# A change to a kernel

A Trainium2 kernel in raw Bass. Each change is traced through the code before it is run; then its result is given, and at the end why.

## The inputs

From the reference program:

~~~python
kernel_name = 'mk_xattn_ffn_d1_seqx_r4_39b0d5'
~~~

The reference program's inputs, by name, type and shape:

~~~text
x: float32 [2, 1024, 256]
ctx_1024: float32 [2, 64, 256]
fside_BxS2_0: float32 [2, 64]
L0_xattn_in_proj_weight: float32 [768, 256]
L0_xattn_in_proj_bias: float32 [768]
L0_xattn_out_proj_weight: float32 [256, 256]
L0_xattn_out_proj_bias: float32 [256]
L0_ffn_gate_w: float32 [8, 256]
L0_ffn_expert_bias: float32 [8]
L0_ffn_w1: float32 [8, 256, 704]
L0_ffn_w2: float32 [8, 704, 256]
L0_ffn_w3: float32 [8, 256, 704]
~~~

## The kernel

This version passes the check below. Parts that the changes do not touch are left out, as marked.

~~~python
from contextlib import ExitStack
import concourse.bass as bass
from concourse import mybir
ALU = mybir.AluOpType
ACT = mybir.ActivationFunctionType
F32 = mybir.dt.float32
F16 = mybir.dt.float16
I32 = mybir.dt.int32
AX = mybir.AxisListType
P = 128
LN_EPS = 1e-5
TINY = 1.2e-38
def xattn_moe(nc, x, ctx_in, abundance, w_in, b_in, w_out, b_out, gate_w, expert_bias, w1, w2, w3, out):
    B, N, D = x.shape
    S2 = ctx_in.shape[1]
    HD = 16
    H = D // HD
    E, _, F = w1.shape
    KD = D // P
    KF = (F + P - 1) // P
    FL = F - (KF - 1) * P
    UT = N // P
    T = B * UT
    TOK = B * N
    SL = H * S2
    HS = SL // 2
    TOPK = 2
    J = (TOK * TOPK + E * (P - 1)) // P
    NOUT = HD + 1
    W13 = KD * F
    W2H = KF // 2 * D
    HALF = W13 + W2H
    WE = 2 * HALF
    FH = F // 2
    XR = D + E
    assert B == 2 and KD == 2 and E == 8 and UT == 8 and KF == 6 and FL == P // 2
    with ExitStack() as stack:
# ... lines 38 to 45 left out
        w_hi = sb("w_hi", [P, E * WE], F16)
        w_lo = sb("w_lo", [P, E * WE], F16)
        ARENA = T * D + B * KD * SL
        arena = sb("arena", [P, ARENA])
        stage = [[sb(f"stage_w13_{i}", [P, W13]) for i in range(2)], [sb(f"stage_w2_{i}", [P, W2H]) for i in range(2)]]
# ... lines 51 to 59 left out
        take = Region(arena)
# ... lines 61 to 64 left out
        qT_hi, qT_lo = ([take(2 * P, F16) for _ in range(2)] for _ in range(2))
        take = Region(w_hi[:, (E - 1) * WE:E * WE].bitcast(F32))
        prob = [take(SL) for _ in range(2)]
        take = Region(w_lo[:, (E - 1) * WE:E * WE].bitcast(F32))
        probT = [take(SL) for _ in range(2)]
        xn = [sb(f"xn{i}", [P, D]) for i in range(2)]
        xn2 = [sb(f"xn2{i}", [P, D]) for i in range(2)]
        take = Region(arena)
        oneh_b = take(T * TOPK * P, F16).rearrange("p (n s) -> p n s", s=P)
        oneh_a = take(T * TOPK * J).rearrange("p (n j) -> p n j", j=J)
        val_a = take(T * TOPK * (J + 1), F16).rearrange("p (n j) -> p n j", j=J + 1)
        count_w = take(E * T).rearrange("p (e t) -> p e t", e=E)
        assert take.at <= T * D
        take = Region(arena, T * D)
# ... lines 79 to 81 left out
        tile_cmp = take(J * E).rearrange("p (j e) -> p j e", j=J)
        r_small = [take(T * E).rearrange("p (t e) -> p t e", t=T) for _ in range(5)]
        tile_oh = take(J * E).rearrange("p (j e) -> p j e", j=J)
        ee_w = take(E * E).rearrange("p (e f) -> p e f", e=E)
        n_tiles, first_tile, last_tile = take(E), take(E), take(E)
        tile_exp, slot_tok, slot_pad = take(J), take(J), take(J)
        tile_off, idx_get, idx_put = (take(J).bitcast(I32) for _ in range(3))
        pos_k, pos_b, pos_a = (take(T * TOPK).rearrange("p (t k) -> p t k", k=TOPK) for _ in range(3))
        t_max, t_sum = take(T), take(T)
        pos_i = take(T * TOPK).bitcast(I32).rearrange("p (t k) -> p t k", k=TOPK)
        silu_warm = take(1)
# ... lines 93 to 103 stand in the diff
        assert take.at <= T * D + T * E * E + 2 * T * TOPK * E + J * E
        score_w = sb("score_w", [P, E])
        slot_score = [sb(f"slot_score{i}", [P, 1]) for i in range(2)]
        get_now = [sb(f"get_now{i}", [P, 1], I32) for i in range(2)]
# ... lines 108 to 126 left out
        take = Region(w_hi[:, 3 * WE:(E - 1) * WE].bitcast(F32))
# ... lines 128 to 141 left out
        take = Region(w_lo[:, 3 * WE:(E - 1) * WE].bitcast(F32))
# ... lines 143 to 167 left out
        xn2T = sb("xn2T", [P, KD * P])
        logits = sb("logits", [P, T, E])
        sel16 = sb("sel16", [P, T, E], F16)
        bank = [stack.enter_context(nc.psum_tensor(f"bank{i}", [P, 512], F32)) for i in range(2)]
# ... lines 172 to 180 stand in the diff
            ln1_stats ln1_mv ln1_rstd ln1_rstd_b xn_ready xt_ps xt_hi xt_lo q_ps q_hi_s q_lo_s s_ps smax ssub p_exp pt_ps pt_sb
# ... lines 182 to 188 stand in the diff
        xn2_st = [s["xn2_st0"], s["xn2_st1"]]
        x2_st = [s["x2_st0"], s["x2_st1"]]
        gathered = [s["gat0"], s["gat1"]]
        def back(u, par, k):
            return u + (par - k) // 2, (par - k) % 2
        def attention_steps(eng, step):
            for t in range(6):
                step(t // 2, t % 2, t)
            with eng.Fori(3, UT - 1) as u:
# ... lines 198 to 204 left out
        PIECES = [(0, g, kind, g) for g in range(2) for kind in range(2)]
        AHEAD = len(PIECES)
        at_step = []
        for t in range(STEPS):
            at_step.append([len(PIECES)])
            PIECES.append((*STEP_HALVES[t // 2], t % 2, 0))
            if t - t % 2 in BESIDE:
                at_step[t].append(len(PIECES))
                PIECES.append((*BESIDE[t - t % 2], t % 2, 1))
        LATE = len(PIECES)
        PIECES += [(E - 1, g, kind, 1 - g) for g in range(2) for kind in range(2)]
        assert len({p[:3] for p in PIECES}) == len(PIECES) == 4 * E
        def loop_piece(u, par):
            return 2 * u + par + (at_step[6][0] - 6)
        def rank(n):
            same = [m for m in range(n) if PIECES[m][2:] == PIECES[n][2:]]
            return len(same), same[-1] if same else None
        def piece_columns(n):
            e, g, kind, _ = PIECES[n]
            at = e * WE + g * HALF + kind * W13
            return slice(at, at + (W13, W2H)[kind])
        def loop_columns(u, par):
            return bass.ds((u - 1) * WE + par * W13, (W13, W2H)[par])
        def here(t, lag):
            return t is None or 0 <= t - lag < T
# ... lines 230 to 239 stand in the diff
        def rsqrt(eng, r, v, ve, w, w2, chain, base):
            n = [0]
            def go(ins):
                n[0] += 1
                ins.then_inc(s[chain], 1)
                eng.wait_ge(s[chain], base + n[0])
            def scalar_op(*operands):
                if not isinstance(base, int):
                    carry(eng)
                go(eng.tensor_scalar(*operands))
            scalar_op(ve, v, LN_EPS, None, ALU.add)
            scalar_op(r.bitcast(I32), ve.bitcast(I32), -0.5, float(0x5F3759DF), ALU.mult, ALU.add)
            go(eng.tensor_tensor(w, r, r, ALU.mult))
            go(eng.tensor_tensor(w, w, ve, ALU.mult))
            scalar_op(w2, w, 0.375, -1.25, ALU.mult, ALU.add)
            go(eng.tensor_tensor(w2, w2, w, ALU.mult))
            scalar_op(w2, w2, 1.875, None, ALU.add)
            go(eng.tensor_tensor(r, r, w2, ALU.mult))
            go(eng.tensor_tensor(w, r, r, ALU.mult))
            go(eng.tensor_tensor(w, w, ve, ALU.mult))
            scalar_op(w2, w, -0.5, 1.5, ALU.mult, ALU.add)
            go(eng.tensor_tensor(r, r, w2, ALU.mult))
            assert n[0] == RSQRT_OPS
        def v_bank(b):
            return bk7[:, 0:D] if b == 0 else pt_ps2[:, 512:512 + D]
        assert J % 2 == 1
        block = stack.enter_context(nc.Block())
        @block.sync
        def _(sp):
            sp.dma_start(ctx_n, ctx_in.rearrange("b s d -> (b s) d")).then_inc(s["ctx_load"], 16)
            w_in_v = w_in.rearrange("(r p) d -> p r d", p=P)
            sp.dma_start(prep[:, 2:6, :], w_in_v[:, 2:6, :]).then_inc(s["wkv_load"], 16)
            sp.dma_start(prep[:, 0:2, :], w_in_v[:, 0:2, :]).then_inc(s["wq_load"], 16)
            sp.dma_start(wo_n, w_out.rearrange("(r p) d -> p r d", p=P)).then_inc(s["wo_load"], 16)
            sp.wait_ge(s["wkv_load"], 16)
            for b in range(B):
                sp.dma_start(xs[:, b:T:2, :], x[b].rearrange("(u p) d -> p u d", p=P)).then_inc(s[f"x_load{b}"], 16)
            def load(n, kind=None, expert=None):
                if kind is None:
                    e, g, kind, buf = PIECES[n]
                    if rank(n)[0]:
                        sp.wait_ge(s["whi"], rank(n)[1] + 1)
                        sp.wait_ge(s["wlo"], rank(n)[1] + 1)
                else:
                    e, g, buf = bass.ds(expert, 1), 0, 0
                    sp.wait_ge(s["whi"], n - 1)
                    sp.wait_ge(s["wlo"], n - 1)
                dst, loaded = stage[kind][buf], w_loads[kind][buf]
                if kind == 0:
                    src = (w1, w3)[g][e]
                    src = src.rearrange("(k p) f -> p k f", p=P) if expert is None else src.rearrange("e (k p) f -> p (e k) f", p=P)
                    sp.dma_start(dst.rearrange("p (k f) -> p k f", k=KD), src).then_inc(loaded, 16)
                    return
                src = w2[e] if expert is None else w2[e].rearrange("e f d -> (e f) d")
                c0 = g * KF // 2 * P
                full = KF // 2 - 1
                sp.dma_start(dst[:, 0:full * D].rearrange("p (c d) -> p c d", c=full),
                             src[c0:c0 + full * P, :].rearrange("(c p) d -> p c d", p=P)).then_inc(loaded, 16)
                c0 += full * P
                for r in range(2):
                    rows = c0 + r * FL if g == 0 else c0
                    sp.dma_start(dst[r * FL:(r + 1) * FL, full * D:W2H], src[rows:rows + FL, :]).then_inc(loaded, 16)
            for n in range(AHEAD):
                load(n)
            sp.wait_ge(s["consts"], N_CONST_EARLY)
            sp.dma_start(acc[TOK:TOK + P, :], zero_rows).then_inc(s["zero_st"], 16)
            load(AHEAD)
            def step(u, par, t):
                if t is None:
                    load(loop_piece(u, par) + 1, 1 - par, u + par - 1)
                if t == T - 2:
                    load(at_step[t][1])
                if t is not None and t + 1 < STEPS:
                    for n in at_step[t + 1]:
# ... lines 314 to 317 left out
                if here(t, 2):
                    bu, bt = u - 1, 2 * u + par - 2
                    if t is None:
                        acc_d = acc_v[par, bass.ds(bu, 1)].rearrange("u p d -> p (u d)")
                        x_s = xs[:, bass.ds(bt, 1), :].rearrange("p u d -> p (u d)")
                    else:
                        acc_d, x_s = acc_v[par, bu], xs[:, bt, :]
                    sp.wait_ge(s["x2_ready"], bt + 1)
                    sp.dma_start(acc_d, x_s).then_inc(x2_st[par], 16)
                if here(t, 3):
# ... lines 328 to 333 left out
                    sp.wait_ge(s["xn2_ready"], bt + 1)
                    sp.dma_start(tab_d, xn2[bp][:, :]).then_inc(xn2_st[bp], 16)
# ... lines 336 to 338 left out
            sp.wait_ge(s["scores_in"], 2)
# ... lines 340 to 342 left out
            sp.wait_ge(s["put_done"], 16 * J)
            sp.dma_start(out.rearrange("b n d -> (b n) d"), acc[0:TOK, :]).then_inc(s["copied"], 16)
            sp.wait_ge(s["copied"], 16)
        @block.gpsimd
        def _(pool):
# ... lines 348 to 361 left out
            const(pool.affine_select(out=head_mask[:, :], in_=head_mask[:, :], compare_op=ALU.is_ge, fill=0.0,
                                     base=0, pattern=[[-HD, 8]], channel_multiplier=1))
            const(pool.affine_select(out=head_mask[:, :], in_=head_mask[:, :], compare_op=ALU.is_ge, fill=0.0,
                                     base=HD - 1, pattern=[[HD, 8]], channel_multiplier=-1))
            const(pool.memset(key_diag[:, :], 0.0))
            for half in range(2):
                const(pool.affine_select(out=key_diag[:, :], in_=key_diag[:, :], compare_op=ALU.not_equal, fill=1.0,
                                         base=-half * S2, pattern=[[-1, S2]], channel_multiplier=1))
# ... lines 370 to 376 left out
            for c in range(2):
                for dst, src in ((kb_hi, kT_hi), (kb_lo, kT_lo)):
                    pool.tensor_tensor(dst[:, c, 1, :].rearrange("p (h s) -> p h s", h=8),
                                       src[:, c, 1:2, :].broadcast_to([P, 8, S2]),
                                       head_mask[:, :, None].broadcast_to([P, 8, S2]), ALU.mult).then_inc(s["kb_pool"], 1)
            const(pool.iota(iota_p[:, :], pattern=[[1, P]], base=0, channel_multiplier=0,
                            allow_small_or_imprecise_dtypes=True))
            const(pool.iota(pad_row[:, :], pattern=[[0, 1]], base=TOK + 1, channel_multiplier=1,
                            allow_small_or_imprecise_dtypes=True))
            for b in range(B):
                const(pool.iota(tok_id[:, b:T:2], pattern=[[P, UT]], base=b * N + 1, channel_multiplier=1,
                                allow_small_or_imprecise_dtypes=True))
            const(pool.memset(lower[:, :, :], 1.0))
            const(pool.affine_select(out=lower[:, :, :], in_=lower[:, :, :], compare_op=ALU.is_gt, fill=0.0, base=0,
                                     pattern=[[1, E], [-1, E]], channel_multiplier=0))
            const(pool.memset(tie[:, :, :], -TINY))
            const(pool.affine_select(out=tie[:, :, :], in_=tie[:, :, :], compare_op=ALU.is_gt, fill=0.0, base=0,
                                     pattern=[[1, E], [-1, E]], channel_multiplier=0))
            const(pool.iota(tile_edge[:, :, :], pattern=[[0, E], [P, T]], base=0, channel_multiplier=0,
                            allow_small_or_imprecise_dtypes=True))
            assert n_c[0] == N_CONST
            pool.wait_ge(s["bias_parts"], 1)
            for b in range(B):
                pool.tensor_tensor(beta[:, b, :].rearrange("p (h s) -> p h s", h=H),
                                   bias16[:, b * H:(b + 1) * H, None].broadcast_to([P, H, S2]),
                                   key_diag[:, None, :].broadcast_to([P, H, S2]), ALU.mult).then_inc(s["beta_s"], 1)
            def weights_low(number, staged, cols):
                pool.wait_ge(s["whi"], number + 1)
                pool.tensor_tensor(w_lo[:, cols], staged[:, :], w_hi[:, cols], ALU.subtract).then_inc(s["wlo"], 1)
            def piece_low(n):
                kind, buf = PIECES[n][2:]
                weights_low(n, stage[kind][buf], piece_columns(n))
            for n in range(AHEAD):
                piece_low(n)
            def step(u, par, t):
                tt = 2 * u + par
                if t == 1:
                    pool.wait_ge(s["ln1_mv"], T)
                    rsqrt(pool, rs_all[:, FIRST:T], mv_all[:, FIRST:T, 1], rsw1[:, 0:REST],
                          rsw1[:, REST:2 * REST], rsw1[:, 2 * REST:3 * REST], "ln1_rstd_b", 0)
                if here(t, 3):
                    bt = tt - 3
                    pool.wait_ge(s["ln2_mv"], bt + 1)
                    rsqrt(pool, rs2[:, :], mv2[:, 1:2], rsw2[:, 0:1], rsw2[:, 1:2], rsw2[:, 2:3], "ln2_rstd",
                          bt * RSQRT_OPS)
                if t is None:
                    weights_low(loop_piece(u, par), stage[par][0], loop_columns(u, par))
                else:
                    for n in at_step[t]:
                        piece_low(n)
            attention_steps(pool, step)
            pool.wait_ge(s["o_ps"], T)
            for n in range(LATE, len(PIECES)):
# ... lines 430 to 436 left out
            def gather(j, par, dyn):
                col = bass.ds(j, 1) if dyn else slice(j, j + 1)
                pool.tensor_copy(get_now[par][:, :], idx_get[:, col]).then_inc(s["get_idx"], 1)
                pool.wait_ge(s["get_idx"], j + 1)
                carry(pool)
                pool.indirect_dma_start(out=gx[par], out_offset=None, in_=table[:, :],
                                        in_offset=bass.IndirectOffsetOnAxis(ap=get_now[par][:, 0:1], axis=0))\
                    .then_inc(gathered[par], 16)
# ... lines 445 to 456 stand in the diff
                    pool.tensor_copy(put_now[q][:, :], idx_put[:, col]).then_inc(s["put_idx"], 1)
                    pool.wait_ge(s["put_idx"], j)
                    pool.wait_ge(s["y_ready"], j)
                    if not static or j >= 2:
                        pool.wait_ge(s["put_done"], 16 * (j - 1))
                    carry(pool)
                    pool.indirect_dma_start(out=acc[:, :],
                                            out_offset=bass.IndirectOffsetOnAxis(ap=put_now[q][:, 0:1], axis=0),
                                            in_=y_sb[q], in_offset=None, compute_op=ALU.add)\
                        .then_inc(s["put_done"], 16)
            expert_steps(pool, step)
        @block.scalar
        def _(act):
# ... lines 470 to 472 left out
            act.dma_start(gate_n[:, :], gate_w).then_inc(s["row_loads"], 16)
            act.dma_start(bv_row[:, :], b_in[2 * D:3 * D].rearrange("(a n) -> a n", a=1)).then_inc(s["row_loads"], 16)
            act.dma_start(bo_all[:, :], b_out.rearrange("(a n) -> a n", a=1).broadcast_to([P, D]))\
                .then_inc(s["bo_load"], 16)
            act.dma_start(ebias[:, :], expert_bias.rearrange("(a n) -> a n", a=1).broadcast_to([P, E]))\
                .then_inc(s["eb_load"], 16)
            def weights_high(cols, count, kind, buf):
                loads = 16 if kind == 0 else 48
                act.wait_ge(w_loads[kind][buf], loads * (count + 1))
                act.activation(w_hi[:, cols], stage[kind][buf][:, :], ACT.Copy).then_inc(s["whi"], 1)
            def piece_high(n):
                weights_high(piece_columns(n), rank(n)[0], *PIECES[n][2:])
            act.wait_ge(s["ab_floor"], 1)
            act.activation(ab_log[:, :], ab_log[:, :], ACT.Ln).then_inc(s["ab_log_s"], 1)
            act.wait_ge(s["wkT_ps"], 1)
            act.activation(wkT, sc_ps[0][:, 0:KD * D].rearrange("p (k n) -> p k n", k=KD), ACT.Copy).then_inc(s["wkT_sb"], 1)
            act.wait_ge(s["wvT_ps"], 1)
            act.activation(wvT, sc_ps[0][:, 512:512 + KD * D].rearrange("p (k n) -> p k n", k=KD), ACT.Copy)\
                .then_inc(s["wvT_sb"], 1)
            act.wait_ge(s["wqT_ps"], 1)
            act.activation(wq_hi, sc_ps[0][:, 0:KD * D].rearrange("p (k n) -> p k n", k=KD), ACT.Copy)\
                .then_inc(s["wq_hi_s"], 1)
            act.wait_ge(s["woT_ps"], 1)
            act.activation(woT[:, :, :], pt_ps2[:, 0:2 * D].rearrange("p (k n) -> p k n", k=2), ACT.Copy)\
                .then_inc(s["woT_sb"], 1)
            for b in range(B):
                act.wait_ge(s["v_ps"], b + 1)
                act.wait_ge(s["ab_mask_s"], 1)
                for r in range(2):
                    rows = slice(r * S2, (r + 1) * S2)
                    act.activation(v_blk[rows, b, :, r * NOUT:r * NOUT + HD],
                                   v_bank(b)[rows, :].rearrange("p (j r d) -> p j r d", j=8, r=2)[:, :, r, :], ACT.Identity,
                                   scale=ab_mask[rows, b:b + 1]).then_inc(s["v_sb"], 1)
                    act.activation(v_blk[rows, b, :, r * NOUT + HD:(r + 1) * NOUT],
                                   ab_mask[rows, b:b + 1, None].broadcast_to([S2, 8, 1]), ACT.Copy).then_inc(s["v_sb"], 1)
            def tokens_high(tt):
                act.wait_ge(s["xt_ps"], tt + 1)
                if not isinstance(tt, int) or tt >= 1:
                    act.wait_ge(s["q_ps"], tt)
                act.activation(xT_hi, bk6[:, 0:KD * P], ACT.Copy).then_inc(s["xt_hi"], 1)
            def queries_high(tt, par):
                act.wait_ge(s["q_ps"], tt + 1)
                if not isinstance(tt, int) or tt >= 2:
                    act.wait_ge(s["s_ps"], 2 * (tt - 1))
                act.activation(qT_hi[par], bk7[:, 0:2 * P], ACT.Copy).then_inc(s["q_hi_s"], 1)
# ... lines 518 to 521 left out
            def step(u, par, t):
# ... lines 523 to 534 left out
                if here(t, 4):
                    bt = tt - 4
                    act.wait_ge(s["x2t_ps"], bt + 1)
                    if t is None or bt >= 1:
                        act.wait_ge(s["logit_ps"], bt)
                    act.activation(xn2T[:, :], pt_ps2[:, 0:KD * P], ACT.Copy).then_inc(s["x2t_sb"], 1)
                if t is None:
                    weights_high(loop_columns(u, par), rank(at_step[6][0])[0] + u - 3, par, 0)
                elif t < T:
                    piece_high(at_step[t][0])
                if here(t, 2):
                    bt = tt - 2
                    act.wait_ge(s["ot_ps"], bt + 1)
                    if t is None or bt >= 1:
                        act.wait_ge(s["attn_ps"], bt)
                    act.activation(oT[:, :], bk6[:, KD * P:2 * KD * P], ACT.Copy).then_inc(s["ot_sb"], 1)
                if here(t, -1):
                    queries_high(tt + 1, 1 - par)
                if here(t, 1):
                    bt = tt - 1
                    for c in range(2):
                        act.wait_ge(s["pt_ps"], 2 * bt + c + 1)
                        act.activation(probT[1 - par][:, c * HS:(c + 1) * HS], pt_ps2[:, c * HS:(c + 1) * HS], ACT.Copy)\
                            .then_inc(s["pt_sb"], 1)
                if t is not None:
                    for n in at_step[t][t < T:]:
                        piece_high(n)
            attention_steps(act, step)
            act.wait_ge(s["pt_ps"], 2 * T)
            piece_high(LATE)
            act.wait_ge(s["exp_in"], 2)
            act.activation(r_small[1][:, EARLY:T, :], r_small[1][:, EARLY:T, :], ACT.Exp).then_inc(s["exp_out"], 1)
# ... lines 567 to 592 stand in the diff
            def link(ins):
                n_d[0] += 1
                ins.then_inc(s["prep_dve"], 1)
                dve.wait_ge(s["prep_dve"], n_d[0])
            n_d = [0]
            dve.wait_ge(s["cols_ps"], 1)
            dve.tensor_copy(cols6, pt_ps2[:, 0:6]).then_inc(s["cols_sb"], 1)
# ... lines 600 to 603 left out
            for c in range(2):
                dve.tensor_scalar(bq_blk[:, c, :], head_mask[:, :], bias_qk[:, c:c + 1], None, ALU.mult)\
                    .then_inc(s["bq_s"], 1)
            dve.wait_ge(s["ctxT_ps"], 1)
            for k in range(KD):
                dve.tensor_copy(ctxD[:, k],
                                bk6[:, k * P:(k + 1) * P].rearrange("p (b s) -> p b s", b=B)[:, :, None, :]
                                .broadcast_to([P, B, 2, S2])).then_inc(s["ctx_sb"], 1)
            dve.wait_ge(s["gT_ps"], 1)
            dve.tensor_copy(gateT[:, :, :], bk7[:, 0:KD * E].rearrange("p (k e) -> p k e", k=KD)).then_inc(s["gT_sb"], 1)
            for c in range(2):
                dve.wait_ge(s["kT_ps"], c + 1)
                dve.tensor_scalar(kT[:, c].rearrange("p b r s -> p (b r s)"), sc_ps[1][:, c * 512:c * 512 + B * P],
                                  bias_qk[:, 2 + c:3 + c], HD ** -0.5, ALU.add, ALU.mult).then_inc(s["kT_sb"], 1)
# ... lines 618 to 620 left out
            dve.tensor_tensor(kT_lo, kT[:, :, :, 0, :], kT_hi, ALU.subtract).then_inc(s["kT16"], 1)
            dve.wait_ge(s["kT16"], 2)
            for c in range(2):
                for dst, src in ((kb_hi, kT_hi), (kb_lo, kT_lo)):
                    dve.tensor_tensor(dst[:, c, 0, :].rearrange("p (h s) -> p h s", h=8),
                                      src[:, c, 0:1, :].broadcast_to([P, 8, S2]),
                                      head_mask[:, :, None].broadcast_to([P, 8, S2]), ALU.mult).then_inc(s["kb_dve"], 1)
# ... lines 628 to 655 left out
            def ln1(t, tt, par):
                at = slice(tt, tt + 1) if t is not None else bass.ds(tt, 1)
# ... lines 658 to 679 left out
            def gate_shift(a, b):
                dve.wait_ge(s["logit_sb"], b)
                rlink(dve.tensor_reduce(t_max[:, a:b], logits[:, a:b, :], AX.X, ALU.max))
                dve.tensor_tensor(ex[:, a:b, :], logits[:, a:b, :], t_max[:, a:b, None].broadcast_to([P, b - a, E]),
                                  ALU.subtract).then_inc(s["exp_in"], 1)
            def gate_scores(a, b, group):
# ... lines 686 to 688 left out
                dve.tensor_tensor(score[:, a:b, :], ex[:, a:b, :], t_sum[:, a:b, None].broadcast_to([P, b - a, E]),
                                  ALU.mult).then_inc(s["scores_in"], 1)
# ... lines 691 to 704 left out
            def step(u, par, t):
# ... lines 706 to 731 left out
                if here(t, 2):
# ... lines 733 to 736 left out
                    dve.tensor_tensor(o_sb[:, :].rearrange("p (h n) -> p h n", h=H), ov[:, :, 0:HD],
                                      o_inv[:, :, None].broadcast_to([P, H, HD]), ALU.mult).then_inc(s["o_norm"], 1)
# ... lines 739 to 746 left out
                if here(t, 0):
# ... lines 748 to 751 left out
                    dve.tensor_tensor(prob[par].rearrange("p (h n) -> p h n", h=H), sv,
                                      top[:, :, None].broadcast_to([P, H, S2]), ALU.subtract).then_inc(s["ssub"], 1)
# ... lines 754 to 771 left out
                if here(t, 4):
# ... lines 773 to 777 left out
                    dve.tensor_copy(lo, bk6[:, 0:E]).then_inc(s["logit_sb"], 1)
                if t == T + 1:
                    gate_shift(0, EARLY)
                if here(t, 2):
# ... lines 782 to 784 left out
                    dve.tensor_tensor(xt, bk6[:, KD * P:2 * KD * P], xt, ALU.add).then_inc(s["x2_ready"], 1)
# ... lines 786 to 819 left out
            def one_hot_b(i):
                nn = slice(i * NP // 2, (i + 1) * NP // 2)
                dve.tensor_tensor(oneh_b[:, nn, :], iota_p[:, None, :].broadcast_to([P, NP // 2, P]),
                                  pb[:, nn, None].broadcast_to([P, NP // 2, P]), ALU.is_equal).then_inc(s["oneh_ready"], 1)
            rlink(dve.tensor_tensor(oneh_a, iota_p[:, None, 0:J].broadcast_to([P, NP, J]),
                                    pa[:, :, None].broadcast_to([P, NP, J]), ALU.is_equal))
            dve.tensor_tensor(val_a[:, :, 0:J].rearrange("p (t k) j -> p t k j", k=TOPK),
                              oneh_a.rearrange("p (t k) j -> p t k j", k=TOPK),
                              tok_id[:, :, None, None].broadcast_to([P, T, TOPK, J]), ALU.mult)\
# ... lines 829 to 831 left out
            rlink(dve.tensor_tensor(tile_cmp[:, :, :], iota_p[:, 0:J, None].broadcast_to([P, J, E]),
                                    last_tile[:, None, :].broadcast_to([P, J, E]), ALU.is_ge))
            rlink(dve.tensor_reduce(tile_exp[:, :], tile_cmp[:, :, :], AX.X, ALU.add))
            dve.wait_ge(s["slots_ps"], 1)
            rlink(dve.tensor_copy(slot_tok[:, :], bk7[:, 64:64 + J]))
            dve.tensor_scalar(idx_get[:, :], slot_tok[:, :], -1.0, 0.0, ALU.add, ALU.max).then_inc(s["get_ready"], 1)
            rlink(dve.tensor_scalar(slot_pad[:, :], slot_tok[:, :], 0.0, pad_row[:, 0:1], ALU.is_equal, ALU.mult))
            dve.scalar_tensor_tensor(out=idx_put[:, :], in0=slot_tok[:, :], scalar=-1.0, in1=slot_pad[:, :],
                                     op0=ALU.add, op1=ALU.add).then_inc(s["put_ready"], 1)
            rlink(dve.tensor_scalar(tile_exp[:, :], tile_exp[:, :], float(E - 1), None, ALU.min))
            rlink(dve.tensor_tensor(tile_oh[:, :, :], iota_p[:, None, 0:E].broadcast_to([P, J, E]),
                                    tile_exp[:, :, None].broadcast_to([P, J, E]), ALU.is_equal))
# ... lines 844 to 883 stand in the diff
            pe.wait_ge(s["consts"], N_CONST_EARLY)
            idt = ident[:, :]
            pe.wait_ge(s["row_loads"], 16 * ROW_DMAS)
            pe.transpose(pt_ps2[:, 0:6], rows6, ident[0:6, 0:6]).then_inc(s["cols_ps"], 1)
            pe.wait_ge(s["ctx_load"], 16)
            for k in range(KD):
                ins = pe.transpose(bk6[:, k * P:(k + 1) * P], ctx_n[:, k * P:(k + 1) * P], idt)
            ins.then_inc(s["ctxT_ps"], 1)
            pe.wait_ge(s["wkv_load"], 16)
            for i, done in enumerate(("wkT_ps", "wvT_ps")):
                for k in range(KD):
                    for r in range(2):
                        ins = pe.transpose(sc_ps[0][:, i * 512 + k * D + r * P:i * 512 + k * D + (r + 1) * P],
                                           prep[:, 2 + 2 * i + r, k * P:(k + 1) * P], idt)
                ins.then_inc(s[done], 1)
            for k in range(KD):
                ins = pe.transpose(bk7[:, k * E:(k + 1) * E], gate_n[:, k * P:(k + 1) * P], ident[0:E, 0:E])
# ... lines 901 to 903 left out
            for c in range(2):
                for k in range(KD):
                    ins = pe.matmul(sc_ps[1][:, c * 512:c * 512 + B * P], wkT[:, k, c * P:(c + 1) * P],
# ... lines 907 to 940 left out
            def queries(tt):
                pe.wait_ge(s["xt_lo"], tt + 1)
                for c in range(2):
                    o = bk7[:, c * P:(c + 1) * P]
                    cc = slice(c * P, (c + 1) * P)
                    for k in range(KD):
                        kk = slice(k * P, (k + 1) * P)
# ... lines 948 to 963 left out
            def step(u, par, t):
# ... lines 965 to 1042 left out
                if here(t, 2):
# ... lines 1044 to 1047 left out
                    o = bk6[:, KD * P:2 * KD * P]
# ... lines 1049 to 1053 left out
            def earlier_partitions(start):
                ins = pe.matmul(bk6[:, 0:T * E], before_half[:, :], sel16[:, :, :].rearrange("p t e -> p (t e)"),
# ... lines 1056 to 1058 left out
            for t in range(T - 1):
                pe.matmul(bk6[:, (t + 1) * E:T * E].rearrange("p (t e) -> p t e", e=E), ones16[:, :],
# ... lines 1061 to 1063 left out
            for t in range(T):
                ins = pe.matmul(bk7[:, 0:E], ones16[:, :], sel16[:, t, :], start=t == 0, stop=t == T - 1)
            ins.then_inc(s["prefix_ps"], 1)
            for n in range(T * TOPK):
                if n % T == 0:
                    pe.wait_ge(s["oneh_ready"], 2 + n // T)
                ins = pe.matmul(bk7[:, 64:64 + J], oneh_b[:, n, :], val_a[:, n, 0:J], start=n == 0,
                                stop=n == T * TOPK - 1)
# ... lines 1072 to 1112 stand in the diff
                    pe.wait_ge(s["ht_lo"], 2 * j)
                    if not static or j >= 2:
                        pe.wait_ge(s["y_ready"], j - 1)
                    for c in range(KF):
                        off = W13 + c * D if c < KF // 2 else HALF + W13 + (c - KF // 2) * D
                        cc = slice(c * P, (c + 1) * P)
                        cols = bass.ds(w_before + off, D)
                        pe.matmul(bk7[:, 0:D], hT_hi[q][:, cc], w_hi[:, cols], start=c == 0, stop=False)
                        if c < KF - 1:
                            pe.matmul(bk7[:, 0:D], hT_lo[q][:, cc], w_hi[:, cols], start=False, stop=False)
                        rows = P if c < KF - 1 else FL
                        ins = pe.matmul(bk7[:, 0:D], hT_hi[q][0:rows, cc], w_lo[0:rows, cols], start=False,
                                        stop=c == KF - 1)
                    ins.then_inc(s["y_ps"], 1)
# ... lines 1127 to 1134 left out
def kernel(**inputs):
# ... lines 1136 to 1141 left out
    for name in _INS:
        a = _np.ascontiguousarray(inputs[name])
        arrays[f"in_{name}"] = a
        args.append(nc.dram_tensor(f"in_{name}", a.shape, _mybir.dt.from_np(a.dtype), kind="ExternalInput").ap())
    shape = inputs["x"].shape
    args.append(nc.dram_tensor("out_0", shape, _mybir.dt.float32, kind="ExternalOutput").ap())
# ... lines 1148 to 1150 left out
~~~

## The check

Each version is built for the chip and then run in the instruction-level simulator with its race detector on. The run must end, and the outputs must be finite and agree with the reference within bounds. A version can fail by a data race, a semaphore race, a deadlock, NaN or inf, wrong values, a read of memory that it has not written, or a refusal by the build. The simulator fills memory that was never written with NaN and refuses most reads of bytes that still belong to an earlier tile. The race detector takes semaphore waits and drains, with what follows from them, as order. Queue order serves between TensorE's matmuls and transposes, except in the row-tile case below; on another engine it does not order a compute instruction's write after an earlier compute instruction's read, whatever the distance. It also counts as data races, when nothing orders them, two engines on one PSUM bank and 32-partition quadrant, reads included; two matmuls from different row tiles of one tiling mode into one bank and quadrant; and two Pool instructions in which different Q7 cores both read or both write the same 16 partitions, the cores being counted from each operand's start partition. A wait on an engine's compute instruction covers its earlier compute instructions. Most reads of SBUF or PSUM bytes last written under another tensor's name are refused, padding included.

## Change 1, to the kernel above

~~~diff
--- before.py
+++ after.py
@@ -93,11 +93,13 @@
         EARLY = T - 4
         take = Region(arena)
         LC = (KF - 1) * P
+        LB = 4 * P
         hid = [take(KF * P) for _ in range(2)]
-        sil = [take(F) for _ in range(2)]
+        sil = [take(KF * P) for _ in range(2)]
         hT_hi = [take(KF * P, F16) for _ in range(2)]
         hT_lo = [take(LC, F16) for _ in range(2)]
-        y_sb = [take(D) for _ in range(2)]
+        y_sb = [xn2[i][:, :] for i in range(2)]
+        gs = [xn[i][:, :] for i in range(2)]
         gx = [take(XR) for _ in range(2)]
         gT_hi = [take(KD * P, F16) for _ in range(2)]
         gT_lo = [take(KD * P, F16) for _ in range(2)]
@@ -172,9 +174,9 @@
         sc_ps = [stack.enter_context(nc.psum_tensor(f"sc{i}", [P, 1024], F32)) for i in range(2)]
         pt_ps2 = stack.enter_context(nc.psum_tensor("ptps", [P, 1024], F32))
         bk6, bk7 = bank
-        h1_ps = sc_ps[0][:, :].rearrange("p (c n) -> p c n", c=2)[:, :, 0:FH]
-        h3_ps = sc_ps[1][:, :].rearrange("p (c n) -> p c n", c=2)[:, :, 0:FH]
-        hT_ps = pt_ps2[:, 0:KF * P]
+        up_ps = [sc_ps[i][:, 0:LB] for i in range(2)]
+        end_ps = [sc_ps[i][:, LB:LB + 3 * P] for i in range(2)]
+        gate_ps = [pt_ps2[:, i * LB:(i + 1) * LB] for i in range(2)]
         names = """consts ctx_load wkv_load wq_load wo_load row_loads bo_load eb_load x_load0 x_load1 w_loads00 w_loads01 w_loads10 w_loads11 xn2_st0 xn2_st1 x2_st0 x2_st1 score_st zero_st
             cols_ps cols_sb ctxT_ps ctx_sb wkT_ps wkT_sb wvT_ps wvT_sb woT_ps woT_sb gT_ps gT_sb kT_ps kT_sb kT16 kb_dve kb_pool wqT_ps wq_hi_s wq_lo_s
             v_ps v_sb ab_floor ab_mask_s ab_log_s bq_s bias_ps prep_dve bias_parts beta_s bo_s
@@ -182,7 +184,7 @@
             o_ps o_recip o_norm ot_ps ot_sb attn_ps x2_ready ln2_stats ln2_mv ln2_rstd xn2_ready
             x2t_ps x2t_sb logit_ps logit_sb whi wlo
             route exp_in exp_out silu_table scores_in selected prefix_ps oneh_ready slots_ps get_ready put_ready experts_ready
-            get_idx gat0 gat1 put_idx put_done sc_tmp sc_ready gt_ps gt_hi gt_lo h_ps silu_done h_ready ht_ps ht_hi ht_lo
+            get_idx gat0 gat1 put_idx put_done sc_tmp sc_ready scaled gt_ps gt_hi gt_lo h_ps silu_done h_ready ht_hi ht_lo
             y_ps y_ready copied carried_dve carried_pool""".split()
         s = {n: sem(n) for n in names}
         w_loads = [[s["w_loads00"], s["w_loads01"]], [s["w_loads10"], s["w_loads11"]]]
@@ -230,10 +232,10 @@
         def expert_steps(eng, step):
             for j in range(3):
                 step(j, j % 2)
-            with eng.Fori(1, (J - 3) // 2) as v:
+            with eng.Fori(1, (J - 5) // 2) as v:
                 step(2 * v + 1, 1)
                 step(2 * v + 2, 0)
-            for j in range(J - 2, J + 1):
+            for j in range(J - 4, J + 1):
                 step(j, j % 2)
         def carry(eng):
             eng.sem_inc(s["carried_dve" if eng.engine == nc.vector.engine else "carried_pool"], 1)
@@ -445,12 +447,13 @@
             gather(0, 0, False)
             gather(1, 1, False)
             pool.wait_ge(s["put_ready"], 1)
+            pool.wait_ge(s["scaled"], 1)
+            gather(2, 0, False)
             def step(j, par):
                 static = isinstance(j, int)
-                if not static or j + 2 < J:
-                    pool.wait_ge(s["gt_ps"], j + 1)
-                    pool.wait_ge(s["sc_tmp"], j + 1)
-                    gather(j + 2, par, not static)
+                if not static or j + 3 < J:
+                    pool.wait_ge(s["scaled"], j + 2)
+                    gather(j + 3, 1 - par, not static)
                 if not static or j >= 1:
                     q = 1 - par
                     col = slice(j - 1, j) if static else bass.ds(j - 1, 1)
@@ -567,26 +570,36 @@
             for n in range(LATE + 1, len(PIECES)):
                 piece_high(n)
             act.activation(silu_warm, ident[:, 0:1], ACT.Silu).then_inc(s["silu_table"], 1)
+            def rows_scaled(j, par):
+                act.wait_ge(s["sc_ready"], j + 1)
+                if not isinstance(j, int) or j >= 2:
+                    act.wait_ge(s["gt_ps"], j - 1)
+                act.activation(gs[par][:, :], gx[par][:, 0:D], ACT.Copy, scale=slot_score[par][:, 0:1])\
+                    .then_inc(s["scaled"], 1)
             def rows_high(j, par):
                 act.wait_ge(s["gt_ps"], j + 1)
                 if not isinstance(j, int) or j >= 2:
-                    act.wait_ge(s["h_ps"], 2 * (j - 1))
+                    act.wait_ge(s["h_ps"], 3 * (j - 1))
                 act.activation(gT_hi[par], bk6[:, 0:KD * P], ACT.Copy).then_inc(s["gt_hi"], 1)
+            rows_scaled(0, 0)
+            rows_scaled(1, 1)
             rows_high(0, 0)
             def step(j, par):
                 static = isinstance(j, int)
+                if not static or j + 1 < J:
+                    rows_high(j + 1, 1 - par)
                 if not static or j < J:
-                    act.wait_ge(s["sc_ready"], j + 1)
-                    for c in range(2):
-                        act.wait_ge(s["h_ps"], 2 * j + c + 1)
-                        act.activation(sil[par].rearrange("p (c n) -> p c n", c=2)[:, c, :], h1_ps[:, c, :], ACT.Silu,
-                                       scale=slot_score[par][:, 0:1]).then_inc(s["silu_done"], 1)
-                    if not static or j + 1 < J:
-                        rows_high(j + 1, 1 - par)
-                    act.wait_ge(s["ht_ps"], j + 1)
+                    act.wait_ge(s["h_ps"], 3 * j + 1)
+                    act.activation(sil[par][:, 0:LB], up_ps[par], ACT.Silu).then_inc(s["silu_done"], 1)
+                    act.wait_ge(s["h_ps"], 3 * j + 2)
+                    act.activation(sil[par][:, LB:KF * P], end_ps[par][:, 0:2 * P], ACT.Silu).then_inc(s["silu_done"], 1)
+                if not static or j + 2 < J:
+                    rows_scaled(j + 2, par)
+                if not static or j < J:
+                    act.wait_ge(s["h_ready"], 4 * (j + 1))
                     if not static or j >= 2:
                         act.wait_ge(s["y_ps"], j - 1)
-                    act.activation(hT_hi[par], hT_ps, ACT.Copy).then_inc(s["ht_hi"], 1)
+                    act.activation(hT_hi[par], hid[par], ACT.Copy).then_inc(s["ht_hi"], 1)
             expert_steps(act, step)
         @block.vector
         def _(dve):
@@ -844,40 +857,53 @@
             dve.tensor_scalar(tile_off[:, :], tile_exp[:, :], float(WE), None, ALU.mult).then_inc(s["experts_ready"], 1)
             dve.wait_ge(s["put_ready"], 1)
             dve.wait_ge(s["experts_ready"], 1)
-            def slots(j, par):
+            def scores_of(j, par):
                 static = isinstance(j, int)
                 dve.wait_ge(gathered[par], 16 * ((j - par) // 2 + 1) if static else 8 * (j - par) + 16)
                 oh = tile_oh[:, j, :] if static else tile_oh[:, bass.ds(j, 1), :].rearrange("p u e -> p (u e)")
                 if not static or j >= 1:
                     dve.wait_ge(s["sc_ready"], j)
+                if not static or j >= 2:
+                    dve.wait_ge(s["scaled"], j - 1)
                 dve.tensor_tensor(score_w[:, :], gx[par][:, D:XR], oh, ALU.mult).then_inc(s["sc_tmp"], 1)
                 dve.wait_ge(s["sc_tmp"], j + 1)
                 dve.tensor_reduce(slot_score[par][:, :], score_w[:, :], AX.X, ALU.add).then_inc(s["sc_ready"], 1)
+            def rows_low(j, par):
                 dve.wait_ge(s["gt_hi"], j + 1)
                 dve.tensor_tensor(gT_lo[par], bk6[:, 0:KD * P], gT_hi[par], ALU.subtract).then_inc(s["gt_lo"], 1)
-            slots(0, 0)
+            scores_of(0, 0)
+            scores_of(1, 1)
+            rows_low(0, 0)
             def step(j, par):
                 static = isinstance(j, int)
+                if not static or j + 1 < J:
+                    rows_low(j + 1, 1 - par)
+                if not static or j + 2 < J:
+                    scores_of(j + 2, par)
                 if not static or j < J:
-                    for a, b, at in ((0, FH, 0), (FH, F, FH), (LC, F, F)):
-                        c = a // FH
-                        dve.wait_ge(s["silu_done"], 2 * j + c + 1)
-                        dve.scalar_tensor_tensor(out=hid[par][:, at:at + b - a], in0=h3_ps[:, c, a - c * FH:b - c * FH],
-                                                 scalar=slot_score[par][:, 0:1], in1=sil[par][:, a:b],
-                                                 op0=ALU.mult, op1=ALU.mult).then_inc(s["h_ready"], 1)
-                    if not static or j + 1 < J:
-                        slots(j + 1, 1 - par)
+                    dve.wait_ge(s["silu_done"], 2 * j + 2)
+                    if not static or j >= 2:
+                        dve.wait_ge(s["ht_hi"], j - 1)
+                    dve.tensor_tensor(hid[par][:, LB:LC], end_ps[par][:, 2 * P:3 * P], sil[par][:, LB:LC], ALU.mult)\
+                        .then_inc(s["h_ready"], 1)
+                    for rows in (slice(0, FL), slice(FL, P)):
+                        dve.tensor_tensor(hid[par][rows, LC:KF * P], end_ps[par][FL:P, P:2 * P],
+                                          sil[par][0:FL, LC:KF * P], ALU.mult).then_inc(s["h_ready"], 1)
                 if not static or j >= 1:
                     q = 1 - par
                     dve.wait_ge(s["y_ps"], j)
                     if not static or j >= 3:
                         dve.wait_ge(s["put_done"], 16 * (j - 2))
-                    dve.tensor_copy(y_sb[q], bk7[:, 0:D]).then_inc(s["y_ready"], 1)
+                    dve.tensor_copy(y_sb[q][:, :], bk7[:, 0:D]).then_inc(s["y_ready"], 1)
                 if not static or j < J:
+                    dve.wait_ge(s["h_ps"], 3 * j + 3)
+                    dve.tensor_tensor(hid[par][:, 0:LB], gate_ps[par], sil[par][:, 0:LB], ALU.mult).then_inc(s["h_ready"], 1)
                     dve.wait_ge(s["ht_hi"], j + 1)
-                    dve.tensor_tensor(hT_lo[par], hT_ps[:, 0:LC], hT_hi[par][:, 0:LC], ALU.subtract).then_inc(s["ht_lo"], 1)
-                    dve.tensor_tensor(hT_hi[par][FL:P, LC:KF * P], hT_ps[FL:P, LC:KF * P], hT_hi[par][FL:P, LC:KF * P],
-                                      ALU.subtract).then_inc(s["ht_lo"], 1)
+                    if not static or j >= 2:
+                        dve.wait_ge(s["y_ps"], j - 1)
+                    dve.tensor_tensor(hT_lo[par], hid[par][:, 0:LC], hT_hi[par][:, 0:LC], ALU.subtract).then_inc(s["ht_lo"], 1)
+                    dve.tensor_tensor(hT_hi[par][FL:P, LC:KF * P], hid[par][FL:P, LC:KF * P],
+                                      hT_hi[par][FL:P, LC:KF * P], ALU.subtract).then_inc(s["ht_lo"], 1)
             expert_steps(dve, step)
         @block.tensor
         def _(pe):
@@ -1072,41 +1098,47 @@
             ins.then_inc(s["slots_ps"], 1)
             pe.wait_ge(s["experts_ready"], 1)
             pe.wait_ge(s["wlo"], len(PIECES))
-            def x_rows(j, par, j1):
-                pe.wait_ge(gathered[par], j1)
+            def x_rows(j, par):
+                pe.wait_ge(s["scaled"], j + 1)
                 if not isinstance(j, int) or j >= 1:
                     pe.wait_ge(s["gt_lo"], j)
                 for k in range(KD):
-                    ins = pe.transpose(bk6[:, k * P:(k + 1) * P], gx[par][:, k * P:(k + 1) * P], idt)
+                    ins = pe.transpose(bk6[:, k * P:(k + 1) * P], gs[par][:, k * P:(k + 1) * P], idt)
                 ins.then_inc(s["gt_ps"], 1)
-            x_rows(0, 0, 16)
+            def hidden(o, par, at):
+                for k in range(KD):
+                    kk = slice(k * P, (k + 1) * P)
+                    pe.matmul(o, at(w_hi, k), gT_hi[par][:, kk], start=k == 0, stop=False)
+                    pe.matmul(o, at(w_hi, k), gT_lo[par][:, kk], start=False, stop=False)
+                    ins = pe.matmul(o, at(w_lo, k), gT_hi[par][:, kk], start=False, stop=k == KD - 1)
+                return ins
+            x_rows(0, 0)
             def step(j, par):
                 static = isinstance(j, int)
                 q = 1 - par
+                if not static or j + 1 < J:
+                    x_rows(j + 1, q)
                 if not static or j < J:
                     col = slice(j, j + 1) if static else bass.ds(j, 1)
                     w_at = pe.value_load(tile_off[0:1, col], min_val=0, max_val=(E - 1) * WE)
-                if not static or j >= 1:
-                    pe.wait_ge(s["h_ready"], 3 * j)
+                    def plain(half, c):
+                        return lambda w, k: w[:, bass.ds(w_at + (half * HALF + k * F + c * P), P)]
+                    def mixed(w, k):
+                        pair = w[:, bass.ds(w_at + (k * F + LC), HALF + FL)]
+                        return bass.AP(pair.tensor, pair.offset, [pair.ap[0], (HALF, 2), (1, FL)],
+                                       runtime_checks=pair.runtime_checks)
+                    pe.wait_ge(s["gt_lo"], j + 1)
                     if not static or j >= 2:
-                        pe.wait_ge(s["ht_lo"], 2 * (j - 1))
-                    for c in range(KF):
-                        ins = pe.transpose(hT_ps[:, c * P:(c + 1) * P], hid[q][:, c * P:(c + 1) * P], idt)
-                    ins.then_inc(s["ht_ps"], 1)
-                if not static or j < J:
-                    pe.wait_ge(s["gt_lo"], j + 1)
-                    for c in range(2):
-                        for ps, half in ((h1_ps, 0), (h3_ps, 1)):
-                            for k in range(KD):
-                                kk = slice(k * P, (k + 1) * P)
-                                cols = bass.ds(w_at + (half * HALF + k * F + c * FH), FH)
-                                pe.matmul(ps[:, c, :], gT_hi[par][:, kk], w_hi[:, cols], start=k == 0, stop=False)
-                                pe.matmul(ps[:, c, :], gT_lo[par][:, kk], w_hi[:, cols], start=False, stop=False)
-                                ins = pe.matmul(ps[:, c, :], gT_hi[par][:, kk], w_lo[:, cols], start=False,
-                                                stop=k == KD - 1)
-                        ins.then_inc(s["h_ps"], 1)
-                if not static or j + 1 < J:
-                    x_rows(j + 1, q, 16 * ((j + 1 - q) // 2 + 1) if static else 8 * (j + 1 - q) + 16)
+                        pe.wait_ge(s["h_ready"], 4 * (j - 1))
+                    for c in range(4):
+                        ins = hidden(up_ps[par][:, c * P:(c + 1) * P], par, plain(0, c))
+                    ins.then_inc(s["h_ps"], 1)
+                    hidden(end_ps[par][:, 0:P], par, plain(0, 4))
+                    hidden(end_ps[par][:, P:2 * P], par, mixed)
+                    hidden(end_ps[par][:, 2 * P:3 * P], par, plain(1, 4)).then_inc(s["h_ps"], 1)
+                    for c in range(4):
+                        ins = hidden(gate_ps[par][:, c * P:(c + 1) * P], par, plain(1, c))
+                    ins.then_inc(s["h_ps"], 1)
                 if not static or j >= 1:
                     colp = slice(j - 1, j) if static else bass.ds(j - 1, 1)
                     w_before = pe.value_load(tile_off[0:1, colp], min_val=0, max_val=(E - 1) * WE)
~~~

### Trace

1. The diff, hunk by hunk.
   - Arena: `LB` = 512; `sil` goes from 704 to 768 columns; `y_sb` moves onto `xn2`; new `gs` sits on `xn`; later arena regions shift.
   - PSUM: `up_ps`, `end_ps` and `gate_ps` replace `h1_ps`, `h3_ps` and `hT_ps`.
   - Semaphores: `scaled` is added and `ht_ps` dropped.
   - `expert_steps`: loop bound `(J - 5) // 2`, tail from `J - 4`.
   - Pool: `gather(2)` is in the prologue, then `gather(j + 3)` behind `scaled`.
   - ACT: `rows_scaled`, new Silu reads, and `hT_hi` taken from `hid`.
   - DVE: `scores_of`, `rows_low`, four `hid` products, `hT_lo` from `hid`.
   - PE: transposes of `gs`, transposed hidden products through `hidden`, and `mixed`.

2. Trip counts. TOK = 2048, so J = (4096 + 1016) // 128 = 39. The old loop `Fori(1, 18)` had its tail at 37, so the end is exclusive. The new loop runs v = 1..16, giving j = 3..34, and the tail is 35..39. Every j from 0 to 39 occurs once. In the last looped step, j + 3 = 37 is valid. Static step 35 gathers 38 and step 36 gathers nothing. Parity of j + 3 is `1 - par`. The count closes.

3. Arena. In fp32 columns: `hid` 0..1536, `sil` to 3072, `hT_hi` to 3840, `hT_lo` to 4480, `gx` to 5008, `gT_hi` to 5264, `gT_lo` to 5520. The assert limit is 4096 + 1024 + 512 + 312 = 5944. `tile_oh`, the index columns and `tile_off` follow `tile_cmp`; the names of lines 79 to 81 are left out, but the assert marks where the reusable part ends. Could the first gather strike routing data still in use? `gather(0)` needs indices from `slot_tok`, which follows `slots_ps`; the shown front regions are consumed before that. `get_ready` comes later than the ranking work on DVE. The hidden lines permit no finer check.

4. `y_sb` on `xn2`. One old reader is the store `sp.dma_start(tab_d, xn2[bp][:, :])`. The first new write is DVE's copy at j = 1. It follows `gathered`, and a gather of `table` must follow those stores; that wait is in omitted lines. `gs` on `xn`: ACT first writes after `sc_ready` >= 1, long after the PE transposes whose `xt_ps` ACT itself awaited. Both are written under their own tensor's name before their new reads.

5. PSUM layout. `up_ps[i]` is the first bank of `sc_ps[i]`, `end_ps[i]` is 384 columns of its second, and `gate_ps[i]` is one bank of `ptps`. `bk6` and `bk7` make eight. The Trainium skill's PSUM page says a starting matmul clears the bits of the whole bank. Each chunk finishes its six matmuls before the next chunk starts, so no open sum is lost.

6. Layout of the product. `hidden` uses weights [D chunk, F chunk] as stationary and `gT` [D chunk, tokens] as moving, so it gives [F chunk, tokens], which is what `hT_hi[q][:, cc]` needs as stationary in the down product. `mixed` takes columns 640..703 of w1 and, `HALF` further, of w3: 2 x 64 = 128 output rows. Its slice reaches at most 704 + 640 + 2176 + 64 = 3584, below WE = 4352. Dim 0 is kept from `pair.ap[0]`, and the runtime checks are passed on.

7. Last chunk. Silu fills `sil[:, 512:768]`. Rows 0..63 of `sil[640:768]` are the up part, while rows 64..127 of `end_ps[:, 128:256]` are the gate part. The loop writes their product to rows 0..63 and to rows 64..127. Is the duplicate wanted? The loader copies the last 64 w2 rows twice for g = 1, and DVE turns rows 64..127 of `hT_hi` into the low part. Yes.
   Are the operands legal? One input is PSUM and one SBUF, each starting at 0 or 64 with 64 rows. The skill's VectorE page applies both the hang rule and the NCC_IBIR297 comparison to SBUF inputs, of which there is one here. At most one tensor comes from PSUM.

8. Scaling. Formerly silu(s·h1)·s·h3; now s·x enters both products, which is the same by linearity. ACT `Copy` with a [P, 1] scale is an ordinary pointer scale in the affine step. Earlier code uses `Identity` for that form; the Trainium skill mentions Copy's own operand handling but states no refusal. A small doubt remains.

9. Gather buffers. `gather(j + 3)` waits `scaled` >= j + 2, so `rows_scaled(j + 1)` has read that `gx`. It had waited `sc_ready` >= j + 2, so DVE's score read is also done, and DVE had waited for gather j + 1, so `get_now` is free. `gather(2)` waits `scaled` >= 1 for gather 0. Only one gather per semaphore is in flight, so each count has one meaning.

10. `gs` and `bk6`. `rows_scaled(j)` waits `gt_ps` >= j - 1, covering transposes of j - 2. `x_rows(j + 1)` waits `scaled` >= j + 2 and `gt_lo` >= j + 1, so `bk6` has been read by ACT and DVE. `rows_high(j + 1)` waits `h_ps` >= 3j, all hidden matmuls of j - 1. `rows_low` follows `gt_hi`, so `gT_lo` is free as well. `slot_score` reuse waits `scaled` >= j - 1; `score_w` reuse waits `sc_ready` >= j.

11. PSUM reuse. At j >= 2 PE waits `h_ready` >= 4(j - 1). Each DVE step increments it 1 + 2 + 1 = 4 times, so step j - 2 is complete, and it had waited `silu_done` >= 2(j - 2) + 2, covering ACT's reads. At j = 0 and 1, `gt_lo` places PE after the attention readers. ACT reads `end_ps` before `silu_done` 2j + 2 and DVE after it; the gate bank is read after 3j + 3. No bank collision is found.

12. `hid` reuse. DVE at step j writes `hid[par]`, read at j - 2 by ACT and by DVE itself. ACT's read is covered by `ht_hi` >= j - 1. Does only queue order cover DVE's own reads? Step j - 1 waited `y_ps` >= j - 1, and PE had waited `ht_lo` >= 2(j - 1) before those matmuls, so both reads are complete. For j = 2 that is `y_ps` >= 1 behind `ht_lo` >= 2. Closed by the `y_ps` wait ahead of the copy to `y_sb`.

13. `sil` and `hT`. ACT rewrites `sil[par]` after its own wait `h_ready` >= 4(j - 1) in step j - 2. `hT_hi[par]` waits `y_ps` >= j - 1; `hT_lo` likewise. DVE reads `hid[0:LB]` after `ht_hi` >= j + 1, which follows its `h_ready`. The four products cover all 768 columns and 128 rows, so ACT reads nothing unwritten.

14. Deadlock, middle step j = 10. PE `x_rows(11)` needs `scaled` 12 from ACT step 9, which needs `sc_ready` 12 from DVE step 9, which needs gather 11 from Pool step 8. That needs `scaled` 10 from ACT step 7. Within step 10: PE transposes, ACT `gt_hi`, DVE `gt_lo`, PE up and end, ACT Silu, DVE end products, PE y(9), DVE copy and gate, ACT `hT_hi`, DVE `hT_lo`. PE's y(9) needs `ht_lo` 20 from DVE step 9 and `y_ready` 9, also step 9. `put_done` 128 comes from Pool step 8. The order is acyclic. Step 0 runs on the prologue's two scores and scales; step 39 only drains y(38), and SP waits 16 x 39.

15. Weighing. No fault was found. The riskiest new access is DVE's rewrite of `hid[par]` after its own read two steps back, closed by `y_ps` behind `ht_lo`. What remains is builder acceptance of the hand-built stationary pattern and of the scaled Copy. The forecast is a pass.

Verdict before the run: it passes the check (chance of passing: 82 in 100).

### Result

The version was refused by the build.

~~~text
AssertionError: matmul: the stationary operand (lhsT) lowers to [[34816, 128], [2176, 2], [1, 64]], which must be a [K, M] pattern with exactly one free dimension (got 3 dims including the partition dim); slice or rearrange lhsT so its free dims merge (the compiler back end: "RHS AP can only have one free dimension")
  line 1159, in _: expert_steps(pe, step)
  line 234, in expert_steps: step(j, j % 2)
  line 1137, in step: hidden(end_ps[par][:, P:2 * P], par, mixed)
  line 1111, in hidden: pe.matmul(o, at(w_hi, k), gT_hi[par][:, kk], start=k == 0, stop=False)
~~~

## Trying a fix

The build refuses a stationary operand that lowers to [[34816, 128], [2176, 2], [1, 64]]: 128 partitions, then two free dims. The 34816 is the row E * WE of `w_hi`. The other two pairs are `(HALF, 2), (1, FL)`, written by hand in `mixed`, with HALF = 1408 + 768 = 2176 and FL = 64. Two runs of 64 columns that lie 2176 apart cannot merge, so the change's line `return bass.AP(...)` set it off; the plain chunks before it were accepted. A repair must form the last up and gate chunks from single runs and keep the transposed product. Two half-width matmuls would put the gate output at partition 64, a column tile that no printed product uses. Two full-width chunks need only the 128 spare columns of the end bank, so that is chosen. No other printed stationary is built this way.

~~~diff
--- before.py
+++ after.py
@@ -176,5 +176,5 @@
         bk6, bk7 = bank
         up_ps = [sc_ps[i][:, 0:LB] for i in range(2)]
-        end_ps = [sc_ps[i][:, LB:LB + 3 * P] for i in range(2)]
+        end_ps = [sc_ps[i][:, LB:LB + 4 * P] for i in range(2)]
         gate_ps = [pt_ps2[:, i * LB:(i + 1) * LB] for i in range(2)]
         names = """consts ctx_load wkv_load wq_load wo_load row_loads bo_load eb_load x_load0 x_load1 w_loads00 w_loads01 w_loads10 w_loads11 xn2_st0 xn2_st1 x2_st0 x2_st1 score_st zero_st
@@ -888,5 +888,5 @@
                         .then_inc(s["h_ready"], 1)
                     for rows in (slice(0, FL), slice(FL, P)):
-                        dve.tensor_tensor(hid[par][rows, LC:KF * P], end_ps[par][FL:P, P:2 * P],
+                        dve.tensor_tensor(hid[par][rows, LC:KF * P], end_ps[par][0:FL, 3 * P:4 * P],
                                           sil[par][0:FL, LC:KF * P], ALU.mult).then_inc(s["h_ready"], 1)
                 if not static or j >= 1:
@@ -1124,8 +1124,4 @@
                     def plain(half, c):
                         return lambda w, k: w[:, bass.ds(w_at + (half * HALF + k * F + c * P), P)]
-                    def mixed(w, k):
-                        pair = w[:, bass.ds(w_at + (k * F + LC), HALF + FL)]
-                        return bass.AP(pair.tensor, pair.offset, [pair.ap[0], (HALF, 2), (1, FL)],
-                                       runtime_checks=pair.runtime_checks)
                     pe.wait_ge(s["gt_lo"], j + 1)
                     if not static or j >= 2:
@@ -1135,6 +1131,7 @@
                     ins.then_inc(s["h_ps"], 1)
                     hidden(end_ps[par][:, 0:P], par, plain(0, 4))
-                    hidden(end_ps[par][:, P:2 * P], par, mixed)
-                    hidden(end_ps[par][:, 2 * P:3 * P], par, plain(1, 4)).then_inc(s["h_ps"], 1)
+                    hidden(end_ps[par][:, P:2 * P], par, plain(0, 5))
+                    hidden(end_ps[par][:, 2 * P:3 * P], par, plain(1, 4))
+                    hidden(end_ps[par][:, 3 * P:4 * P], par, plain(1, 5)).then_inc(s["h_ps"], 1)
                     for c in range(4):
                         ins = hidden(gate_ps[par][:, c * P:(c + 1) * P], par, plain(1, c))
~~~

`plain` gives one run of 128 columns, already accepted by the build. Its last slice ends at 2176 + 704 + 640 + 128 = 3648, below WE = 4352. Rows 64..127 of the two chunks mix in other loaded weights, but are finite and no product reads them. The end bank is exactly full at 1024 columns, and the semaphore counts stay. A fault after this build point, such as the scaled Copy or a race in the new pipeline, could still show. Chance of passing: 77 in 100.

The patched version passed the check.

The run confirms that the build accepts single runs of 128 columns and that the scaled `ACT.Copy` and the counts hold; the patched version was not run on a chip. The patch cures the fault for the check. It gives up the packed chunk: six more matmuls in each step `j` below J, with half their rows unused. A PSUM bank holds 512 fp32 columns, so the 1024 named before the run is the width of `sc_ps[i]`, whose second bank is now full. "Two half-width matmuls would put the gate output at partition 64" holds only in the packed place; columns `3 * P:4 * P` at partition 0 are another, untested.

## Why change 1 failed

The deciding rule comes from the build's message and holds for a matmul without `perf_mode=DoubleRow`, as here: the stationary operand must lower to exactly one free dimension. Two [step, count] pairs with counts above 1 merge only where the outer step equals the inner step times the inner count, here 64. Before the change, the expert weights were the moving operand, in single runs such as `bass.ds(w_at + (half * HALF + k * F + c * FH), FH)`, and the stationary slices `gT_hi[par][:, kk]` were single runs too.

On a chip. The build refuses this version, so no program exists and nothing reaches a chip.

The trace in hindsight. Step 6 went wrong. It met `(HALF, 2), (1, FL)`, checked that the reach of 3584 stays below 4352 and that dim 0 and the runtime checks are kept, and took bounds for legality. It never asked what shape the stationary side of a matmul may have. Step 15 did name "builder acceptance of the hand-built stationary pattern" as what remained, but left it untested and forecast a pass.

The printed code gave cause to stop. The other printed stationary operands are single runs of columns, such as `hT_hi[q][:, cc]`, and only `mixed` builds its pattern by hand.

The other doubt, in step 8, was empty: the scaled `ACT.Copy` in `rows_scaled` stands unchanged in the patched version, which passed. The trip count of step 2 and the arena sums of step 3 hold.

To carry over. When a change turns a strided or hand-built slice of weights into the stationary operand of a matmul, write out its [step, count] pairs and check that the free dimensions merge into one; staying within bounds is not enough.
